# A change to a kernel

A Trainium2 kernel in Tile for eight cores. Each change is traced through the code before it is run; then its result is given, and at the end why.

## The inputs

From the reference program:

~~~python
kernel_name = 'mk_xattn_ffn_d1_seqx_r2_e02f20'
~~~

The reference program's inputs, by name, type and shape, before any split over the cores:

~~~text
x: bfloat16 [4, 1024, 1024]
ctx_512: bfloat16 [4, 1024, 256]
L0_xattn_W0: bfloat16 [8, 256, 128]
L0_xattn_a_self0: bfloat16 [8, 128]
L0_xattn_a_neigh0: bfloat16 [8, 128]
L0_xattn_b0: bfloat16 [8, 128]
L0_xattn_W1: bfloat16 [8, 1024, 128]
L0_xattn_a_self1: bfloat16 [8, 128]
L0_xattn_a_neigh1: bfloat16 [8, 128]
L0_xattn_b1: bfloat16 [8, 128]
L0_ffn_Wr: bfloat16 [1024, 1]
L0_ffn_br: bfloat16 [1]
L0_ffn_W1: bfloat16 [1024, 4096]
L0_ffn_b1: bfloat16 [4096]
L0_ffn_W2: bfloat16 [4096, 1024]
L0_ffn_b2: bfloat16 [1024]
~~~

## The kernel

This version passes the check below. Lines that stand in the diff are not repeated here, as marked.

~~~python
from contextlib import ExitStack
import numpy as np
from concourse import bass, mybir
from concourse.libnrt import PhysicalAddress, logical_to_physical_core_id, get_dma_mask_from_physical
from concourse.masks import make_identity
BF16 = mybir.dt.bfloat16
F32 = mybir.dt.float32
I32 = mybir.dt.int32
ALU = mybir.AluOpType
AF = mybir.ActivationFunctionType
AX = mybir.AxisListType
ET = mybir.EngineType
NARMS = 256
P = 128
D = 1024
EPS = 1e-5
MASK = 1e10
def input_shard_spec():
    return {}
def route(arm, rank):
    lg = arm.logical - arm.logical % 8 + rank
# ... lines 22 to 29 stand in the diff
    tab = np.zeros((8, P, 12), np.float32)
    for c in range(8):
        for t in range(4):
            n = c * 512 + t * 128 + np.arange(P)
            tab[c, :, t] = n // 64
            tab[c, :, 4 + t] = n % 64
        tab[c, :, 8:10] = (0.6 * 2.0 ** -23, 1e-30) if c % 2 else 0.0
    tab_d = nc.inline_tensor(tab, name="core_table")
    with tc.sbuf_pool(name="shared", bufs=1) as sh, tc.sbuf_pool(name="wts", bufs=1) as wp, \
            tc.sbuf_pool(name="work", bufs=1) as sb, tc.psum_pool(name="ps", bufs=1) as pp:
        f_rem = sh.tile([P, 4, D], BF16, name="f_rem")
        l_rem = sh.tile([P, 4], F32, name="l_rem")
        fx_rem = sh.tile([P, D + 10], BF16, name="fx_rem")
        r_rem = sh.tile([P, D], BF16, name="r_rem")
        rbox = sh.tile([P, 3, D + 2], BF16, name="rbox")
        inbox = [nc.dram_tensor(f"inbox{t}", [7, P, D], BF16) for t in range(4)]
        def psum(shape, dtype=F32):
            return pp.tile(shape, dtype, name="acc", tag="acc", bufs=4)
        pid = nc.sync.partition_id()
        half = pid % 2
        opid = nc.s_assert_within(pid + 1 - half * 2, 0, 7)
        stack = ExitStack()
        ep = stack.enter_context(tc.sbuf_pool(name="early", bufs=1))
        x_sb = sb.tile([P, 4, D], BF16, name="x_sb")
        def load_x(a, b):
            for k in range(2):
                nc.sync.dma_start(
                    out=x_sb[:, a:b, k * 512:(k + 1) * 512],
                    in_=x8[bass.ds(pid, 1), a * P:b * P, bass.ds((half if k == 0 else 1 - half) * 512, 512)].rearrange("c (t p) d -> p (c t) d", p=P))
        ctx_sb = ep.tile([P, 8, 256], BF16, name="ctx_sb")
        w0_sb = ep.tile([P, 2, D], BF16, name="w0_sb")
        b0_sb = ep.tile([P, 8], BF16, name="b0_sb")
        b1_sb = ep.tile([P, D], BF16, name="b1_sb")
        w1_sb = wp.tile([P, 8, 8, 128], BF16, name="w1_sb")
        w1_in = ins["L0_xattn_W1"][:, :, :].rearrange("h (p k) o -> p h (k o)", k=8)
        load_x(0, 1)
        load_x(1, 2)
        for k, i in ((0, pid), (1, opid)):
            nc.sync.dma_start(out=ctx_sb[:, 4 * k:4 * k + 4, :], in_=ctx8[bass.ds(i, 1), :, :].rearrange("c (t p) f -> p (c t) f", p=P))
        load_x(2, 4)
        for j in range(2):
            nc.sync.dma_start(out=w0_sb[:, j].rearrange("p (h o) -> p h o", h=8),
                              in_=ins["L0_xattn_W0"][:, :, :].rearrange("h (p j) o -> j p h o", j=2)[j])
        nc.sync.dma_start(out=b0_sb[:], in_=ins["L0_xattn_b0"][:, :].rearrange("h o -> (h o)").rearrange("(p k) -> p k", k=8))
        for h in range(0, 8, 4):
            nc.sync.dma_start(out=w1_sb[:, h:h + 4].rearrange("p h k o -> p h (k o)"), in_=w1_in[:, h:h + 4])
        nc.sync.dma_start(out=b1_sb[:], in_=ins["L0_xattn_b1"][:, :].rearrange("h o -> (h o)").partition_broadcast(P))
        tab_sb = wp.tile([P, 12], F32, name="tab_sb")
        nc.sync.dma_start(out=tab_sb[:], in_=tab_d[bass.ds(pid, 1), :, :].rearrange("c p f -> p (c f)"))
        wr_sb = wp.tile([P, D], BF16, name="wr_sb")
        nc.sync.dma_start(out=wr_sb[:], in_=ins["L0_ffn_Wr"][:, :].rearrange("d o -> (d o)").partition_broadcast(P))
        br_sb = wp.tile([P, 1], BF16, name="br_sb")
        nc.sync.dma_start(out=br_sb[:], in_=ins["L0_ffn_br"][:].partition_broadcast(P))
        b2_sb = wp.tile([1, D], BF16, name="b2_sb")
        nc.sync.dma_start(out=b2_sb[:], in_=ins["L0_ffn_b2"][:].unsqueeze(0))
        fb1_sb = wp.tile([16, P], BF16, name="fb1_sb")
        nc.sync.dma_start(out=fb1_sb[:], in_=ins["L0_ffn_b1"][bass.ds(half * 2048, 2048)].rearrange("(i p) -> i p", p=P))
        wf1 = wp.tile([P, 8, 2048], BF16, name="wf1")
        wf1_in = ins["L0_ffn_W1"][:, bass.ds(half * 2048, 2048)].rearrange("(k p) f -> p k f", p=P)
        wf2 = wp.tile([P, 16, D], BF16, name="wf2")
        wf2_in = ins["L0_ffn_W2"][bass.ds(half * 2048, 2048), :].rearrange("(k p) f -> p k f", p=P)
        def load_ffn(i, after):
            for dst, src, n in ((wf1, wf1_in, 2), (wf2, wf2_in, 4)):
                sl = slice(i * n, (i + 1) * n)
                nc.vector.tensor_copy(out=dst[0:1, sl, 0:1], in_=after[0:1, 0:1].unsqueeze(1).broadcast_to([1, n, 1]))
                nc.sync.dma_start(out=dst[:, sl, :], in_=src[:, sl, :])
        ident = wp.tile([P, P], BF16, name="ident")
        make_identity(nc, ident[:])
        ones_row = wp.tile([1, P], BF16, name="ones_row")
        nc.gpsimd.memset(ones_row[:], 1.0)
        mhalf = wp.tile([P, 1], F32, name="mhalf")
        nc.gpsimd.memset(mhalf[:], -0.5)
        diag8 = ep.tile([8, 8, P], BF16, name="diag8")
        nc.gpsimd.memset(diag8[:], 1.0)
        nc.gpsimd.affine_select(out=diag8[:], in_=diag8[:], pattern=[[1, 8], [0, P]], compare_op=ALU.is_equal,
                                fill=0.0, base=0, channel_multiplier=-1)
        warm = wp.tile([P, 512], BF16, name="warm")
        nc.vector.memset(warm[:], 0.0)
        tiny = wp.tile([P, 1], F32, name="tiny")
        nc.scalar.activation(out=tiny[:], in_=warm[:, 0:1], func=AF.Exp)
        def keep_warm(n, src=None):
            w_ps = psum([P, 512])
            for _ in range(n):
                nc.tensor.matmul(w_ps[:], lhsT=warm[:, 0:P], rhs=warm[:] if src is None else src, start=True, stop=True)
# ... lines 114 to 122 stand in the diff
                cc.wait_inc(sem, 16, acquire=[dst])
            at = sb.tile([P, 8, 512], BF16, name="at")
            f_own = sb.tile([P, 4, D], BF16, name="f_own")
            mv = wp.tile([P, 4, 2], F32, name="mv")
            mx = wp.tile([P, 4], F32, name="mx")
            sc = wp.tile([P, 4], F32, name="sc")
            ex, den, ca, hT = ([None] * 4 for _ in range(4))
            def mask(t):
                xt = x_sb[:, t, :]
# ... lines 132 to 217 stand in the diff
            ident32 = wp.tile([P, P], F32, name="ident32")
            make_identity(nc, ident32[:])
            ones32 = wp.tile([P, P], F32, name="ones32")
            nc.gpsimd.memset(ones32[:], 1.0)
            iota_s = wp.tile([P, P], F32, name="iota_s")
            nc.gpsimd.iota(iota_s[:], pattern=[[1, P]], base=0, channel_multiplier=0, allow_small_or_imprecise_dtypes=True)
            tie = wp.tile([P, 4, 512], BF16, name="tie")
            nc.gpsimd.memset(tie[:], -0.5)
            nc.gpsimd.affine_select(out=tie[:], in_=tie[:], pattern=[[-128, 4], [1, 512]], compare_op=ALU.is_ge,
                                    fill=0.5, base=0, channel_multiplier=-1)
            stack.close()
            lp = stack.enter_context(tc.sbuf_pool(name="late", bufs=1, reuse_waits="tile"))
            y_sb = lp.tile([P, 4, D], BF16, name="y_sb")
            base = lp.tile([P, 4, D], BF16, name="base")
            lg = lp.tile([P, 4], F32, name="lg")
# ... lines 233 to 239 stand in the diff
            bsc = lp.tile([P, 4], F32, name="bsc")
            bbi = lp.tile([P, 4], F32, name="bbi")
            z1 = [None] * 4
            def z1_part(t, src, j0, halves):
# ... lines 244 to 278 stand in the diff
                    r = arm.logical % 8
                    if r == 0:
                        cc.wait_inc(s_in[t], 3 * 16 + 4 * 8, acquire=[inbox[t][:, :, :]])
                    else:
                        cc.remote_dma(inbox[t][r - 1], base[:, t, :], remote_sem=s_in[t], **route(arm, 0))
                for arm in tc.SwitchCoreId([ET.SP], n=NARMS):
                    if arm.logical % 8 == 0:
                        nc.sync.dma_start(out=rows[t, 0], in_=base[:, t, :])
                        nc.sync.dma_start(out=rows[t, 1:8], in_=inbox[t][:, :, :])
            for t in range(2):
                z1[t] = psum([P, D])
                z1_part(t, f_own, 0, (0, 1))
# ... lines 291 to 364 stand in the diff
            b_ps = psum([P, D])
# ... lines 366 to 420 stand in the diff
                    done = []
                    def scatter(rows):
                        one = nc.gpsimd.indirect_dma_start(
                            out=out_rows, out_offset=bass.IndirectOffsetOnAxis(ap=rows[:, D:D + 2].bitcast(I32), axis=0),
                            in_=rows[:, 0:D], in_offset=None, bounds_check=4095, oob_is_err=False)
                        for d in done:
                            tc.declare_no_dep(one.ins, d, reason="disjoint rows")
                        done.append(one.ins)
                    scatter(r_sum[:])
                    cc.wait_inc(s_rb, 16 + 2 * 8, acquire=[rbox[:]])
                    for b in range(3):
                        scatter(rbox[:, b, :])
                elif r % 2 == 0:
                    cc.remote_dma(rbox[:, r // 2 - 1, :], r_sum[:], remote_sem=s_rb, **route(arm, 0))
            stack.close()
~~~

## The check

Each version is built for the chip and then run in the instruction-level simulator with its race detector on. The run must end, and the outputs must be finite and agree with the reference within bounds. A version can fail by a data race, a semaphore race, a deadlock, NaN or inf, wrong values, a read of memory that it has not written, or a refusal by the build. The simulator fills memory that was never written with NaN and refuses most reads of bytes that still belong to an earlier tile. Tile gives a tile its slot at its first write; tiles of one tag take their slots in the order in which the code first writes them, while other ready work may be reordered; a deadlock over slots is found when the kernel is built.

## Change 1, to the kernel above

~~~diff
--- before.py
+++ after.py
@@ -22,8 +22,14 @@
     ph = logical_to_physical_core_id(lg, arm.node_id_4 & 1, trn_type="TRN2")
     pa = PhysicalAddress.from_phys(ph)
     return dict(pid=pa.pnc, routing_id=pa.rid, dma_engine_mask=get_dma_mask_from_physical(arm.pa.phys, ph))
+class InOrder:
+    def __init__(self, tc, engine):
+        self.tc, self.engine = tc, engine
+    def __getattr__(self, name):
+        return lambda *args, **kw: self.tc.keep_in_program_order(getattr(self.engine, name)(*args, **kw))
 def kernel(tc, ins, outs):
     nc = tc.nc
+    ve, ac, pe = InOrder(tc, nc.vector), InOrder(tc, nc.scalar), InOrder(tc, nc.tensor)
     out_rows = outs[0][:, :, :].flatten_outer_dims()
     x8 = ins["x"][:, :, :].rearrange("b (h n) d -> (b h) n d", h=2)
     ctx8 = ins["ctx_512"][:, :, :].rearrange("b (h n) d -> (b h) n d", h=2)
@@ -114,9 +120,9 @@
         keep_warm(20)
         dpid = nc.vector.partition_id()
         dhalf = dpid % 2
-        with tc.collective(replica_groups=[list(range(8))], sems=12,
+        with tc.collective(replica_groups=[list(range(8))], sems=13,
                            shared_outs=[f_rem[:], l_rem[:], fx_rem[:], r_rem[:], rbox[:]] + [i[:, :, :] for i in inbox]) as cc:
-            s_f, s_in, (s_l, s_fx, s_r, s_rb) = cc.sems[0:4], cc.sems[4:8], cc.sems[8:12]
+            s_f, s_in, s_r, (s_l, s_fx, s_rb) = cc.sems[0:4], cc.sems[4:8], cc.sems[8:10], cc.sems[10:13]
             def swap(dst, src, sem):
                 for arm in tc.SwitchCoreId([ET.Pool], n=NARMS):
                     cc.remote_dma(dst, src, remote_sem=sem, **route(arm, (arm.logical % 8) ^ 1))
@@ -132,86 +138,86 @@
                 tt = slice(t, t + 1)
                 st = sb.tile([P, 2, 6], F32, name="st", bufs=2)
                 for c in range(2):
-                    tc.keep_in_program_order(nc.vector.bn_stats(out=st[:, c, :], in_=xt[:, c * 512:(c + 1) * 512]))
-                nc.vector.bn_aggr(out=mv[:, t, :], in_=st[:].rearrange("p a b -> p (a b)"))
-                nc.vector.tensor_scalar(out=sc[:, tt], in0=mv[:, t, 1:2], scalar1=EPS, scalar2=None, op0=ALU.add)
+                    ve.bn_stats(out=st[:, c, :], in_=xt[:, c * 512:(c + 1) * 512])
+                ve.bn_aggr(out=mv[:, t, :], in_=st[:].rearrange("p a b -> p (a b)"))
+                ve.tensor_scalar(out=sc[:, tt], in0=mv[:, t, 1:2], scalar1=EPS, scalar2=None, op0=ALU.add)
                 nc.gpsimd.tensor_tensor(out=sc[:, tt], in0=sc[:, tt], in1=mhalf[:], op=ALU.pow)
                 m1 = ep.tile([P, 512], BF16, name="m1", bufs=2)
-                tc.keep_in_program_order(nc.vector.tensor_tensor(out=m1[:], in0=xt[:, 0:512], in1=xt[:, 512:1024], op=ALU.max))
-                nc.vector.tensor_tensor(out=m1[:, 0:256], in0=m1[:, 0:256], in1=m1[:, 256:512], op=ALU.max)
-                nc.vector.tensor_reduce(out=mx[:, tt], in_=m1[:, 0:256], axis=AX.X, op=ALU.max)
+                ve.tensor_tensor(out=m1[:], in0=xt[:, 0:512], in1=xt[:, 512:1024], op=ALU.max)
+                ve.tensor_tensor(out=m1[:, 0:256], in0=m1[:, 0:256], in1=m1[:, 256:512], op=ALU.max)
+                ve.tensor_reduce(out=mx[:, tt], in_=m1[:, 0:256], axis=AX.X, op=ALU.max)
                 dd = ep.tile([P, D], BF16, name="dd", bufs=2)
-                nc.vector.tensor_scalar(out=dd[:], in0=xt, scalar1=mx[:, tt], scalar2=MASK, op0=ALU.subtract, op1=ALU.mult)
-                ex[t] = ep.tile([P, D], BF16, name="ex", bufs=2)
-                den[t] = sb.tile([P, 1], F32, name="den", bufs=2)
-                nc.scalar.activation(out=ex[t][:], in_=dd[:], func=AF.Exp, scale=sc[:, tt], accum_out=den[t][:])
+                ve.tensor_scalar(out=dd[:], in0=xt, scalar1=mx[:, tt], scalar2=MASK, op0=ALU.subtract, op1=ALU.mult)
+                ex[t] = ep.tile([P, D], BF16, name="ex", bufs=4)
+                den[t] = sb.tile([P, 1], F32, name="den", bufs=4)
+                ac.activation(out=ex[t][:], in_=dd[:], func=AF.Exp, scale=sc[:, tt], accum_out=den[t][:])
             def spread(t):
-                nc.vector.reciprocal(out=den[t][:], in_=den[t][:])
+                ve.reciprocal(out=den[t][:], in_=den[t][:])
                 dgn = sb.tile([P, P], BF16, name="dgn", bufs=2)
-                nc.vector.tensor_scalar(out=dgn[:], in0=ident[:], scalar1=den[t][:], scalar2=None, op0=ALU.mult)
+                ve.tensor_scalar(out=dgn[:], in0=ident[:], scalar1=den[t][:], scalar2=None, op0=ALU.mult)
                 at_ps = psum([P, 8, P])
                 for j in range(8):
-                    nc.tensor.matmul(at_ps[:, j, :], lhsT=ex[t][:, j * P:(j + 1) * P], rhs=dgn[:], start=True, stop=True)
-                nc.scalar.copy(out=at[:, :, t * P:(t + 1) * P], in_=at_ps[:])
+                    pe.matmul(at_ps[:, j, :], lhsT=ex[t][:, j * P:(j + 1) * P], rhs=dgn[:], start=True, stop=True)
+                ac.copy(out=at[:, :, t * P:(t + 1) * P], in_=at_ps[:])
             def gather_ctx(t):
                 c_ps = psum([P, 2, P])
                 for f in range(2):
                     for j in range(8):
-                        nc.tensor.matmul(c_ps[:, f, :], lhsT=ctx_sb[:, j, f::2], rhs=at[:, j, t * P:(t + 1) * P], start=j == 0, stop=j == 7)
+                        pe.matmul(c_ps[:, f, :], lhsT=ctx_sb[:, j, f::2], rhs=at[:, j, t * P:(t + 1) * P], start=j == 0, stop=j == 7)
                 ca[t] = ep.tile([P, 2, P], BF16, name="ca", bufs=2)
-                nc.scalar.copy(out=ca[t][:], in_=c_ps[:])
+                ac.copy(out=ca[t][:], in_=c_ps[:])
             def hidden(t):
                 z_ps = psum([P, 8, P])
                 for c in range(2):
                     ks = slice(4 * c, 4 * c + 4)
-                    nc.tensor.matmul(z_ps[:, ks, :].rearrange("p k n -> p (k n)"), lhsT=b0_t[:], rhs=diag8[:, ks, :].rearrange("c k n -> c (k n)"),
+                    pe.matmul(z_ps[:, ks, :].rearrange("p k n -> p (k n)"), lhsT=b0_t[:], rhs=diag8[:, ks, :].rearrange("c k n -> c (k n)"),
                                      start=True, stop=False)
                     for k in range(4 * c, 4 * c + 4):
                         for f in range(2):
-                            nc.tensor.matmul(z_ps[:, k, :], lhsT=w0_sb[:, f, k::8], rhs=ca[t][:, f, :], start=False, stop=k % 4 == 3 and f == 1)
+                            pe.matmul(z_ps[:, k, :], lhsT=w0_sb[:, f, k::8], rhs=ca[t][:, f, :], start=False, stop=k % 4 == 3 and f == 1)
                 hT[t] = ep.tile([P, 8, P], BF16, name="hT", bufs=2)
                 for c in range(2):
                     ks = slice(4 * c, 4 * c + 4)
                     zf = z_ps[:, ks, :].rearrange("p k n -> p (k n)")
                     e0 = sb.tile([P, 512], F32, name="e0h", bufs=3)
-                    nc.scalar.activation(out=e0[:], in_=zf, func=AF.Exp)
-                    nc.vector.tensor_scalar(out=e0[:], in0=e0[:], scalar1=1.0, scalar2=-1.0, op0=ALU.min, op1=ALU.add)
-                    nc.vector.tensor_tensor(out=hT[t][:, ks, :].rearrange("p k n -> p (k n)"), in0=zf, in1=e0[:], op=ALU.max)
+                    ac.activation(out=e0[:], in_=zf, func=AF.Exp)
+                    ve.tensor_scalar(out=e0[:], in0=e0[:], scalar1=1.0, scalar2=-1.0, op0=ALU.min, op1=ALU.add)
+                    ve.tensor_tensor(out=hT[t][:, ks, :].rearrange("p k n -> p (k n)"), in0=zf, in1=e0[:], op=ALU.max)
             def feat(t):
                 f_ps = psum([P, D])
                 for c in range(2):
                     cs = slice(c * 512, (c + 1) * 512)
                     for k in range(8):
-                        nc.tensor.matmul(f_ps[:, cs], lhsT=hT[t][:, k, :], rhs=w1_sb[:, 4 * c:4 * c + 4, k, :], start=k == 0, stop=k == 7)
-                nc.vector.tensor_tensor(out=f_own[:, t, :], in0=f_ps[:], in1=b1_sb[:], op=ALU.add)
+                        pe.matmul(f_ps[:, cs], lhsT=hT[t][:, k, :], rhs=w1_sb[:, 4 * c:4 * c + 4, k, :], start=k == 0, stop=k == 7)
+                ve.tensor_tensor(out=f_own[:, t, :], in0=f_ps[:], in1=b1_sb[:], op=ALU.add)
             def send_feat(t):
                 swap(f_rem[:, t, :], f_own[:, t, :], s_f[t])
                 load_ffn(t, f_own[:, t, :])
+            b0_ps = psum([8, P], BF16)
+            pe.transpose(out=b0_ps[:], in_=b0_sb[:], identity=ident[:])
+            b0_t = ep.tile([8, P], BF16, name="b0_t")
             mask(0)
             mask(1)
-            b0_ps = psum([8, P], BF16)
-            nc.tensor.transpose(out=b0_ps[:], in_=b0_sb[:], identity=ident[:])
-            b0_t = ep.tile([8, P], BF16, name="b0_t")
-            nc.vector.tensor_copy(out=b0_t[:], in_=b0_ps[:])
+            ve.tensor_copy(out=b0_t[:], in_=b0_ps[:])
             spread(0)
             gather_ctx(0)
             mask(2)
             spread(1)
+            mask(3)
             hidden(0)
             gather_ctx(1)
-            mask(3)
             spread(2)
+            hidden(1)
             feat(0)
-            hidden(1)
             gather_ctx(2)
             spread(3)
             send_feat(0)
+            hidden(2)
             feat(1)
-            hidden(2)
             gather_ctx(3)
             send_feat(1)
+            hidden(3)
             feat(2)
-            hidden(3)
             send_feat(2)
             feat(3)
             send_feat(3)
@@ -233,7 +239,7 @@
             acc = lp.tile([P, 4, 8], F32, name="sums")
             swr = lp.tile([P, 2], F32, name="swr")
             junk2 = lp.tile([P, D], BF16, name="junk2", bufs=1)
-            nc.vector.tensor_scalar(out=junk2[:], in0=wr_sb[:], scalar1=1.0, scalar2=0.0, op0=ALU.mult, op1=ALU.add, accum_out=swr[:, 0:1])
+            ve.tensor_scalar(out=junk2[:], in0=wr_sb[:], scalar1=1.0, scalar2=0.0, op0=ALU.mult, op1=ALU.add, accum_out=swr[:, 0:1])
             nm = lp.tile([P, 4], F32, name="nm")
             vs = lp.tile([P, 4], F32, name="vs")
             rs = lp.tile([P, 4], F32, name="rs")
@@ -244,35 +250,43 @@
                 for c in halves:
                     cs = slice(c * 512, (c + 1) * 512)
                     for j in range(4):
-                        nc.tensor.matmul(z1[t][:, cs], lhsT=at[:, j0 + j, t * P:(t + 1) * P], rhs=src[:, j, cs],
+                        pe.matmul(z1[t][:, cs], lhsT=at[:, j0 + j, t * P:(t + 1) * P], rhs=src[:, j, cs],
                                          start=j0 + j == 0, stop=j0 + j == 7)
+            x1 = [None] * 4
             def tail(t):
                 tt = slice(t, t + 1)
                 e1 = sb.tile([P, D], F32, name="e0", bufs=2)
-                x1 = lp.tile([P, D], F32, name="x1", bufs=2)
+                x1[t] = lp.tile([P, D], F32, name="x1", bufs=2)
                 junk = lp.tile([P, D], BF16, name="junk", bufs=2)
                 for c in range(2):
                     cs = slice(c * 512, (c + 1) * 512)
-                    nc.scalar.activation(out=e1[:, cs], in_=z1[t][:, cs], func=AF.Exp)
-                    nc.vector.scalar_tensor_tensor(out=e1[:, cs], in0=e1[:, cs], scalar=1.0,
+                    ac.activation(out=e1[:, cs], in_=z1[t][:, cs], func=AF.Exp)
+                for c in range(2):
+                    cs = slice(c * 512, (c + 1) * 512)
+                    ve.scalar_tensor_tensor(out=e1[:, cs], in0=e1[:, cs], scalar=1.0,
                                                    in1=x_sb[:, t, bass.ds((dhalf if c == 0 else 1 - dhalf) * 512, 512)], op0=ALU.min, op1=ALU.add)
-                    nc.vector.scalar_tensor_tensor(out=x1[:, cs], in0=z1[t][:, cs], scalar=0.0, in1=e1[:, cs], op0=ALU.max, op1=ALU.add,
+                    ve.scalar_tensor_tensor(out=x1[t][:, cs], in0=z1[t][:, cs], scalar=0.0, in1=e1[:, cs], op0=ALU.max, op1=ALU.add,
                                                    accum_out=acc[:, t, c:c + 1])
-                    nc.scalar.activation(out=junk[:, cs], in_=x1[:, cs], func=AF.Square, accum_out=acc[:, t, 2 + c:3 + c])
-                    nc.vector.scalar_tensor_tensor(out=junk2[:, cs], in0=x1[:, cs], scalar=1.0, in1=wr_sb[:, cs], op0=ALU.mult, op1=ALU.mult,
+                    ac.activation(out=junk[:, cs], in_=x1[t][:, cs], func=AF.Square, accum_out=acc[:, t, 2 + c:3 + c])
+                    ve.scalar_tensor_tensor(out=junk2[:, cs], in0=x1[t][:, cs], scalar=1.0, in1=wr_sb[:, cs], op0=ALU.mult, op1=ALU.mult,
                                                    accum_out=acc[:, t, 4 + c:5 + c])
-                nc.vector.tensor_scalar(out=nm[:, tt], in0=acc[:, t, 0:1], scalar1=acc[:, t, 1:2], scalar2=-1.0 / D, op0=ALU.add, op1=ALU.mult)
-                nc.vector.tensor_scalar(out=acc[:, t, 6:7], in0=nm[:, tt], scalar1=nm[:, tt], scalar2=EPS, op0=ALU.mult, op1=ALU.subtract)
-                nc.vector.tensor_tensor(out=vs[:, tt], in0=acc[:, t, 2:3], in1=acc[:, t, 3:4], op=ALU.add)
-                nc.vector.scalar_tensor_tensor(out=vs[:, tt], in0=vs[:, tt], scalar=1.0 / D, in1=acc[:, t, 6:7], op0=ALU.mult, op1=ALU.subtract)
+                ve.tensor_scalar(out=nm[:, tt], in0=acc[:, t, 0:1], scalar1=acc[:, t, 1:2], scalar2=-1.0 / D, op0=ALU.add, op1=ALU.mult)
+                ve.tensor_scalar(out=acc[:, t, 6:7], in0=nm[:, tt], scalar1=nm[:, tt], scalar2=EPS, op0=ALU.mult, op1=ALU.subtract)
+                ve.tensor_tensor(out=vs[:, tt], in0=acc[:, t, 2:3], in1=acc[:, t, 3:4], op=ALU.add)
+                ve.scalar_tensor_tensor(out=vs[:, tt], in0=vs[:, tt], scalar=1.0 / D, in1=acc[:, t, 6:7], op0=ALU.mult, op1=ALU.subtract)
+                ve.tensor_scalar(out=vs[:, tt], in0=vs[:, tt], scalar1=EPS, scalar2=None, op0=ALU.max)
                 nc.gpsimd.tensor_tensor(out=rs[:, tt], in0=vs[:, tt], in1=mhalf[:], op=ALU.pow)
-                nc.vector.tensor_tensor(out=acc[:, t, 7:8], in0=acc[:, t, 4:5], in1=acc[:, t, 5:6], op=ALU.add)
-                nc.vector.scalar_tensor_tensor(out=acc[:, t, 7:8], in0=nm[:, tt], scalar=swr[:, 0:1], in1=acc[:, t, 7:8], op0=ALU.mult, op1=ALU.add)
-                nc.vector.scalar_tensor_tensor(out=lg[:, tt], in0=acc[:, t, 7:8], scalar=rs[:, tt], in1=br_sb[:], op0=ALU.mult, op1=ALU.add)
-                nc.vector.tensor_scalar(out=bsc[:, tt], in0=rs[:, tt], scalar1=1.0, scalar2=None, op0=ALU.add)
-                nc.vector.tensor_scalar(out=bbi[:, tt], in0=nm[:, tt], scalar1=rs[:, tt], scalar2=-1.0, op0=ALU.mult, op1=ALU.add)
-                nc.vector.tensor_scalar(out=y_sb[:, t, :], in0=x1[:], scalar1=nm[:, tt], scalar2=rs[:, tt], op0=ALU.add, op1=ALU.mult)
-                nc.scalar.activation(out=base[:, t, :], in_=x1[:], func=AF.Identity, scale=bsc[:, tt], bias=bbi[:, tt])
+                ve.tensor_tensor(out=acc[:, t, 7:8], in0=acc[:, t, 4:5], in1=acc[:, t, 5:6], op=ALU.add)
+                ve.scalar_tensor_tensor(out=acc[:, t, 7:8], in0=nm[:, tt], scalar=swr[:, 0:1], in1=acc[:, t, 7:8], op0=ALU.mult, op1=ALU.add)
+                ve.scalar_tensor_tensor(out=lg[:, tt], in0=acc[:, t, 7:8], scalar=rs[:, tt], in1=br_sb[:], op0=ALU.mult, op1=ALU.add)
+            def y_rows(t):
+                tt = slice(t, t + 1)
+                ve.tensor_scalar(out=y_sb[:, t, :], in0=x1[t][:], scalar1=nm[:, tt], scalar2=rs[:, tt], op0=ALU.add, op1=ALU.mult)
+            def base_rows(t):
+                tt = slice(t, t + 1)
+                ve.tensor_scalar(out=bsc[:, tt], in0=rs[:, tt], scalar1=1.0, scalar2=None, op0=ALU.add)
+                ve.tensor_scalar(out=bbi[:, tt], in0=nm[:, tt], scalar1=rs[:, tt], scalar2=-1.0, op0=ALU.mult, op1=ALU.add)
+                ac.activation(out=base[:, t, :], in_=x1[t][:], func=AF.Identity, scale=bsc[:, tt], bias=bbi[:, tt])
             def ship_base(t):
                 rows = out_rows.rearrange("(s t p) d -> t s p d", t=4, p=P)
                 for arm in tc.SwitchCoreId([ET.Pool], n=NARMS):
@@ -291,74 +305,82 @@
             z1_part(0, f_rem, 4, (0, 1))
             tail(0)
             z1_part(1, f_rem, 4, (0, 1))
+            y_rows(0)
+            base_rows(0)
             tail(1)
+            ship_base(0)
             z1[2] = psum([P, D])
             z1_part(2, f_own, 0, (0, 1))
             z1_part(2, f_rem, 4, (0, 1))
+            y_rows(1)
+            base_rows(1)
             tail(2)
-            ship_base(0)
+            ship_base(1)
             z1[3] = psum([P, D])
             for c in range(2):
                 z1_part(3, f_own, 0, (c,))
                 z1_part(3, f_rem, 4, (c,))
+            y_rows(2)
+            base_rows(2)
             tail(3)
             swap(l_rem[:], lg[:], s_l)
             nlg = lp.tile([P, 4], F32, name="nlg")
-            nc.vector.tensor_scalar(out=nlg[:], in0=lg[:], scalar1=-1.0, scalar2=None, op0=ALU.mult)
+            ve.tensor_scalar(out=nlg[:], in0=lg[:], scalar1=-1.0, scalar2=None, op0=ALU.mult)
             lgq = lp.tile([P, 4], F32, name="lgq")
-            nc.vector.scalar_tensor_tensor(out=lgq[:], in0=lg[:], scalar=-1.0, in1=lg[:], op0=ALU.mult, op1=ALU.max)
-            nc.vector.tensor_scalar(out=lgq[:], in0=lgq[:], scalar1=tab_sb[:, 8:9], scalar2=None, op0=ALU.mult)
-            nc.vector.scalar_tensor_tensor(out=lgq[:], in0=lg[:], scalar=tab_sb[:, 9:10], in1=lgq[:], op0=ALU.subtract, op1=ALU.subtract)
+            ve.scalar_tensor_tensor(out=lgq[:], in0=lg[:], scalar=-1.0, in1=lg[:], op0=ALU.mult, op1=ALU.max)
+            ve.tensor_scalar(out=lgq[:], in0=lgq[:], scalar1=tab_sb[:, 8:9], scalar2=None, op0=ALU.mult)
+            ve.scalar_tensor_tensor(out=lgq[:], in0=lg[:], scalar=tab_sb[:, 9:10], in1=lgq[:], op0=ALU.subtract, op1=ALU.subtract)
             sg = lp.tile([P, 4], F32, name="sg")
             q = lp.tile([P, 2, 4], F32, name="q")
             def logit_row(src, name):
                 dg = lp.tile([P, 4, P], F32, name=name)
-                nc.vector.tensor_tensor(out=dg[:], in0=ident32[:].unsqueeze(1).broadcast_to([P, 4, P]),
+                ve.tensor_tensor(out=dg[:], in0=ident32[:].unsqueeze(1).broadcast_to([P, 4, P]),
                                         in1=src[:].unsqueeze(2).broadcast_to([P, 4, P]), op=ALU.mult)
                 row = psum([P, 512])
-                nc.tensor.matmul(row[:], lhsT=ones32[:], rhs=dg[:].rearrange("p a b -> p (a b)"), start=True, stop=True)
+                pe.matmul(row[:], lhsT=ones32[:], rhs=dg[:].rearrange("p a b -> p (a b)"), start=True, stop=True)
                 return row
             row = logit_row(lg, "dg0")
+            y_rows(3)
             row_sb = lp.tile([P, 512], F32, name="row_sb")
-            nc.scalar.copy(out=row_sb[:], in_=row[:])
+            ac.copy(out=row_sb[:], in_=row[:])
             for t in range(4):
                 tt = slice(t, t + 1)
                 junk = lp.tile([P, D], BF16, name="junk", bufs=2)
-                nc.scalar.activation(out=junk[:, 0:512], in_=row[:], func=AF.Sign, bias=nlg[:, tt], accum_out=sg[:, tt])
-                nc.vector.scalar_tensor_tensor(out=junk2[:, 0:512], in0=row_sb[:], scalar=lg[:, tt], in1=tie[:, t, :],
+                ac.activation(out=junk[:, 0:512], in_=row[:], func=AF.Sign, bias=nlg[:, tt], accum_out=sg[:, tt])
+                ve.scalar_tensor_tensor(out=junk2[:, 0:512], in0=row_sb[:], scalar=lg[:, tt], in1=tie[:, t, :],
                                                op0=ALU.is_equal, op1=ALU.mult, accum_out=q[:, 0, tt])
+            base_rows(3)
             cols5 = lp.tile([P, 4, 5], BF16, name="cols5")
             left = lp.tile([P, 4], F32, name="left")
-            nc.vector.tensor_copy(out=cols5[:, :, 0], in_=lg[:])
-            nc.vector.tensor_tensor(out=left[:], in0=lg[:], in1=cols5[:, :, 0], op=ALU.subtract)
-            nc.vector.tensor_copy(out=cols5[:, :, 1], in_=left[:])
-            nc.vector.tensor_tensor(out=cols5[:, :, 2], in0=left[:], in1=cols5[:, :, 1], op=ALU.subtract)
-            nc.vector.tensor_copy(out=cols5[:, :, 3], in_=tab_sb[:, 0:4])
-            nc.vector.tensor_copy(out=cols5[:, :, 4], in_=tab_sb[:, 4:8])
+            ve.tensor_copy(out=cols5[:, :, 0], in_=lg[:])
+            ve.tensor_tensor(out=left[:], in0=lg[:], in1=cols5[:, :, 0], op=ALU.subtract)
+            ve.tensor_copy(out=cols5[:, :, 1], in_=left[:])
+            ve.tensor_tensor(out=cols5[:, :, 2], in0=left[:], in1=cols5[:, :, 1], op=ALU.subtract)
+            ve.tensor_copy(out=cols5[:, :, 3], in_=tab_sb[:, 0:4])
+            ve.tensor_copy(out=cols5[:, :, 4], in_=tab_sb[:, 4:8])
             rk = lp.tile([P, 4], F32, name="rk")
-            nc.vector.tensor_scalar(out=rk[:], in0=sg[:], scalar1=0.5, scalar2=256.0, op0=ALU.mult, op1=ALU.add)
-            nc.vector.tensor_tensor(out=rk[:], in0=rk[:], in1=q[:, 0, :], op=ALU.add)
+            ve.tensor_scalar(out=rk[:], in0=sg[:], scalar1=0.5, scalar2=256.0, op0=ALU.mult, op1=ALU.add)
+            ve.tensor_tensor(out=rk[:], in0=rk[:], in1=q[:, 0, :], op=ALU.add)
             row = logit_row(l_rem, "dg1")
             keep_warm(6)
             sel = lp.tile([P, 4, P], BF16, name="sel")
             for t in range(4):
                 tt = slice(t, t + 1)
-                nc.vector.tensor_scalar(out=junk2[:, 512:1024], in0=row[:], scalar1=lgq[:, tt], scalar2=0.0,
+                ve.tensor_scalar(out=junk2[:, 512:1024], in0=row[:], scalar1=lgq[:, tt], scalar2=0.0,
                                         op0=ALU.is_gt, op1=ALU.add, accum_out=q[:, 1, tt])
-                nc.vector.tensor_scalar(out=sel[:, t, :], in0=iota_s[:], scalar1=q[:, 1, tt], scalar2=rk[:, tt],
+                ve.tensor_scalar(out=sel[:, t, :], in0=iota_s[:], scalar1=q[:, 1, tt], scalar2=rk[:, tt],
                                         op0=ALU.subtract, op1=ALU.is_equal)
-            ship_base(1)
             fx_own = lp.tile([P, D + 10], BF16, name="fx_own")
             sc_ps = psum([P, 5])
             for t in range(4):
-                nc.tensor.matmul(sc_ps[:], lhsT=sel[:, t, :], rhs=cols5[:, t, :], start=t == 0, stop=t == 3)
+                pe.matmul(sc_ps[:], lhsT=sel[:, t, :], rhs=cols5[:, t, :], start=t == 0, stop=t == 3)
             fx_ps = psum([P, 8, P])
             for k in range(8):
                 for t in range(4):
-                    nc.tensor.matmul(fx_ps[:, k, :], lhsT=y_sb[:, t, k * P:(k + 1) * P], rhs=sel[:, t, :], start=t == 0, stop=t == 3)
-            nc.vector.tensor_copy(out=fx_own[:, D:D + 10].bitcast(F32), in_=sc_ps[:])
-            nc.scalar.copy(out=fx_own[:, 512:1024], in_=fx_ps[:, 4:8, :].rearrange("p a b -> p (a b)"))
-            nc.vector.tensor_copy(out=fx_own[:, 0:512], in_=fx_ps[:, 0:4, :].rearrange("p a b -> p (a b)"))
+                    pe.matmul(fx_ps[:, k, :], lhsT=y_sb[:, t, k * P:(k + 1) * P], rhs=sel[:, t, :], start=t == 0, stop=t == 3)
+            ve.tensor_copy(out=fx_own[:, D:D + 10].bitcast(F32), in_=sc_ps[:])
+            ac.copy(out=fx_own[:, 512:1024], in_=fx_ps[:, 4:8, :].rearrange("p a b -> p (a b)"))
+            ve.tensor_copy(out=fx_own[:, 0:512], in_=fx_ps[:, 0:4, :].rearrange("p a b -> p (a b)"))
             swap(fx_rem[:], fx_own[:], s_fx)
             ship_base(2)
             ship_base(3)
@@ -366,55 +388,58 @@
             for c in range(2):
                 cs = slice(c * 512, (c + 1) * 512)
                 for t in range(4):
-                    nc.tensor.matmul(b_ps[:, cs], lhsT=sel[:, t, :], rhs=base[:, t, cs], start=t == 0, stop=t == 3)
+                    pe.matmul(b_ps[:, cs], lhsT=sel[:, t, :], rhs=base[:, t, cs], start=t == 0, stop=t == 3)
             bs = lp.tile([P, D], F32, name="bs")
-            nc.vector.tensor_copy(out=bs[:], in_=b_ps[:])
+            ve.tensor_copy(out=bs[:], in_=b_ps[:])
             fb1_ps = psum([P, 16], BF16)
-            nc.tensor.transpose(out=fb1_ps[:], in_=fb1_sb[:], identity=ident[0:16, 0:16])
+            pe.transpose(out=fb1_ps[:], in_=fb1_sb[:], identity=ident[0:16, 0:16])
             fb1 = lp.tile([P, 16], F32, name="fb1")
-            nc.vector.tensor_copy(out=fb1[:], in_=fb1_ps[:])
+            ve.tensor_copy(out=fb1[:], in_=fb1_ps[:])
             b2h = lp.tile([1, D], BF16, name="b2h")
-            nc.vector.tensor_scalar(out=b2h[:], in0=b2_sb[:], scalar1=0.5, scalar2=None, op0=ALU.mult)
+            ve.tensor_scalar(out=b2h[:], in0=b2_sb[:], scalar1=0.5, scalar2=None, op0=ALU.mult)
             fx = lp.tile([P, 8, P], BF16, name="fx")
-            nc.vector.tensor_tensor(out=fx[:].rearrange("p a b -> p (a b)"), in0=fx_own[:, 0:D], in1=fx_rem[:, 0:D], op=ALU.add)
+            ve.tensor_tensor(out=fx[:].rearrange("p a b -> p (a b)"), in0=fx_own[:, 0:D], in1=fx_rem[:, 0:D], op=ALU.add)
             scs = lp.tile([P, 5], F32, name="scs")
-            nc.vector.tensor_tensor(out=scs[:], in0=fx_own[:, D:D + 10].bitcast(F32), in1=fx_rem[:, D:D + 10].bitcast(F32), op=ALU.add)
+            ve.tensor_tensor(out=scs[:], in0=fx_own[:, D:D + 10].bitcast(F32), in1=fx_rem[:, D:D + 10].bitcast(F32), op=ALU.add)
             ls = lp.tile([P, 1], F32, name="ls")
-            nc.vector.tensor_scalar(out=ls[:], in0=scs[:, 0:1], scalar1=scs[:, 1:2], scalar2=scs[:, 2:3], op0=ALU.add, op1=ALU.add)
+            ve.tensor_scalar(out=ls[:], in0=scs[:, 0:1], scalar1=scs[:, 1:2], scalar2=scs[:, 2:3], op0=ALU.add, op1=ALU.add)
             top_ps = psum([P, 1])
-            nc.tensor.matmul(top_ps[:], lhsT=ones32[0:1, :], rhs=ls[0:1, :], start=True, stop=True)
+            pe.matmul(top_ps[:], lhsT=ones32[0:1, :], rhs=ls[0:1, :], start=True, stop=True)
             ntop = lp.tile([P, 1], F32, name="ntop")
-            nc.vector.tensor_scalar(out=ntop[:], in0=top_ps[:], scalar1=-1.0, scalar2=None, op0=ALU.mult)
+            ve.tensor_scalar(out=ntop[:], in0=top_ps[:], scalar1=-1.0, scalar2=None, op0=ALU.mult)
             es = lp.tile([P, 1], F32, name="es")
-            nc.scalar.activation(out=es[:], in_=ls[:], func=AF.Exp, bias=ntop[:])
+            ac.activation(out=es[:], in_=ls[:], func=AF.Exp, bias=ntop[:])
             tot_ps = psum([P, 1])
-            nc.tensor.matmul(tot_ps[:], lhsT=ones32[:], rhs=es[:], start=True, stop=True)
+            pe.matmul(tot_ps[:], lhsT=ones32[:], rhs=es[:], start=True, stop=True)
             rw = lp.tile([P, 1], F32, name="rw")
-            nc.vector.reciprocal(out=rw[:], in_=tot_ps[:])
-            nc.vector.tensor_tensor(out=rw[:], in0=rw[:], in1=es[:], op=ALU.mult)
+            ve.reciprocal(out=rw[:], in_=tot_ps[:])
+            ve.tensor_tensor(out=rw[:], in0=rw[:], in1=es[:], op=ALU.mult)
             r_sum = lp.tile([P, D + 2], BF16, name="r_sum")
-            nc.vector.scalar_tensor_tensor(out=r_sum[:, D:D + 2].bitcast(I32), in0=scs[:, 3:4], scalar=64.0, in1=scs[:, 4:5],
+            ve.scalar_tensor_tensor(out=r_sum[:, D:D + 2].bitcast(I32), in0=scs[:, 3:4], scalar=64.0, in1=scs[:, 4:5],
                                            op0=ALU.mult, op1=ALU.add)
             hid = lp.tile([P, 16, P], BF16, name="hid")
             o_ps = psum([P, D])
-            for c in range(2):
-                cs = slice(c * 512, (c + 1) * 512)
-                nc.tensor.matmul(o_ps[:, cs], lhsT=ones_row[:], rhs=b2h[:, cs], start=True, stop=False)
             for g in range(2):
                 g_ps = psum([P, 8, P])
                 for q8 in range(8):
                     i = g * 8 + q8
                     for k in range(8):
-                        nc.tensor.matmul(g_ps[:, q8, :], lhsT=wf1[:, k, i * P:(i + 1) * P], rhs=fx[:, k, :], start=k == 0, stop=k == 7)
-                    nc.scalar.activation(out=hid[:, i, :], in_=g_ps[:, q8, :], func=AF.Gelu, bias=fb1[:, i:i + 1])
-            for i in range(16):
-                for c in range(2):
-                    cs = slice(c * 512, (c + 1) * 512)
-                    nc.tensor.matmul(o_ps[:, cs], lhsT=hid[:, i, :], rhs=wf2[:, i, cs], start=False, stop=i == 15)
+                        pe.matmul(g_ps[:, q8, :], lhsT=wf1[:, k, i * P:(i + 1) * P], rhs=fx[:, k, :], start=k == 0, stop=k == 7)
+                    ac.activation(out=hid[:, i, :], in_=g_ps[:, q8, :], func=AF.Gelu, bias=fb1[:, i:i + 1])
             r_own = lp.tile([P, D], BF16, name="r_own")
-            nc.vector.scalar_tensor_tensor(out=r_own[:], in0=o_ps[:], scalar=rw[:], in1=bs[:], op0=ALU.mult, op1=ALU.add)
-            swap(r_rem[:], r_own[:], s_r)
-            nc.vector.tensor_tensor(out=r_sum[:, 0:D], in0=r_own[:], in1=r_rem[:], op=ALU.add)
+            for c in range(2):
+                cs = slice(c * 512, (c + 1) * 512)
+                pe.matmul(o_ps[:, cs], lhsT=ones_row[:], rhs=b2h[:, cs], start=True, stop=False)
+                for i in range(16):
+                    pe.matmul(o_ps[:, cs], lhsT=hid[:, i, :], rhs=wf2[:, i, cs], start=False, stop=i == 15)
+                ve.scalar_tensor_tensor(out=r_own[:, cs], in0=o_ps[:, cs], scalar=rw[:], in1=bs[:, cs], op0=ALU.mult, op1=ALU.add)
+                for arm in tc.SwitchCoreId([ET.Pool], n=NARMS):
+                    r = arm.logical % 8
+                    if r % 2:
+                        cc.remote_dma(r_rem[:, cs], r_own[:, cs], remote_sem=s_r[c], **route(arm, r - 1))
+                    else:
+                        cc.wait_inc(s_r[c], 16, acquire=[r_rem[:, cs]])
+                ve.tensor_tensor(out=r_sum[:, cs], in0=r_own[:, cs], in1=r_rem[:, cs], op=ALU.add)
             for arm in tc.SwitchCoreId([ET.Pool], n=NARMS):
                 r = arm.logical % 8
                 if r == 0:
~~~

### Trace

1. Hunks in order.
- 22: adds `InOrder`; `ve`, `ac`, `pe` wrap the vector, scalar and tensor engines in `tc.keep_in_program_order`.
- 114: `sems=13`; `s_r` becomes two semaphores, `cc.sems[8:10]`, followed by three others.
- 132: engine calls are wrapped; `ex` and `den` go from 2 to 4 buffers; the `b0_ps` transpose moves ahead of `mask(0)`; the mask/spread/hidden/feat order changes.
- 233, 244: `x1` becomes a list; `tail` is split into `tail`, `y_rows`, `base_rows`; `vs` gets a `max` with EPS.
- 291: `y_rows`, `base_rows` and `ship_base` are placed between tails.
- 366: `o_ps` is written after both `g_ps`; the output is made in halves; `swap(r_rem[:], r_own[:], s_r)` becomes a one-way send per half.

2. Semaphores. The slices 0:4, 4:8, 8:10, 10:13 hold 4 + 4 + 2 + 3 = 13 entries, and the last unpacks into three names. Each index is distinct. `s_r[0]` and `s_r[1]` each receive one transfer, from rank r+1, and the wait is for 16, the same full count that `swap` uses. Neither half can satisfy the other's wait.

3. Does in-order issue close a cycle over the early slots? A cycle needs a tile whose slot is released only by a later instruction.
- `ca` (2): `gather_ctx(2)` needs `ca[0]` free, and `hidden(0)` stands earlier. `gather_ctx(3)` needs `hidden(1)`, also earlier.
- `hT` (2): `hidden(2)` needs `feat(0)`, directly above `gather_ctx(2)`. `hidden(3)` follows `feat(1)`.
- `dd` (2): `mask(2)` needs the Exp of tile 0, `mask(3)` that of tile 1; both precede.
- `ex`, `den` (4): four tiles, no reuse, so `mask(3)` before `spread(2)` is safe.
- `dgn`, `m1`, `st`: each is used up inside one function call.
No cycle arises here.

4. PSUM tag `acc`: four slots of two banks, eight in all. `b0_ps` is written early and read by `ve.tensor_copy(out=b0_t[:], in_=b0_ps[:])` after `mask(1)`; no other new `acc` tile stands between. Its input `b0_sb` is loaded by DMA and `ident` is made earlier. `b0_t` is written before `hidden(0)` reads it. Later, `z1[0]` and `z1[1]` open together, `z1[2]` follows `tail(0)`, `z1[3]` follows `tail(1)` and `tail(2)`, so at most a few are live and their readers precede any fifth claim. `o_ps` is now first written after the second `g_ps`; all g readers are `ac.activation` calls above it.

5. Space. `ex` adds two tiles of 1024 × 2 = 2048 bytes, 4 KiB per partition, and `den` a few bytes, in `early`. By the printed tiles `early` is around 32 KiB against nearly twice that for `late`, which takes over after `stack.close()` and does not grow. The peak remains the later phase.

6. Does `x1` with two buffers survive the split? `tail(2)` claims `x1[0]`'s slot; its last readers, `y_rows(0)` and `base_rows(0)`, stand before `tail(1)`. `tail(3)` needs `x1[1]`, whose readers stand before `tail(2)`. `y_rows(3)` and `base_rows(3)` use `x1[3]`, not overwritten later. `y_sb[:, 3]` is written before the `fx_ps` matmuls; `base[:, 3]` before `ship_base(3)` and the `b_ps` matmuls. `nm` and `rs` columns come from the matching tail.

7. Does an earlier `ship_base` stall Pool across cores? Rank 0 waits in `ship_base(0)` for the other seven. They need their own feature swaps, and `base_rows(0)` depends on all of `f_rem`; all four `send_feat` calls stand before `ship_base(0)`, so rank 0 has already sent its features. `ship_base(1)` likewise asks only for tiles the peers produce without rank 0. The remaining `pow` on Pool is only delayed.

8. The `vs` clamp is an SBUF fp32 immediate on VectorE, legal, and with a variance already containing EPS it changes nothing beyond rounding.

9. The output halves. For c = 0, columns 0:512 occupy one bank; the bias matmul has `start=True`, sixteen follow with `stop=i == 15`. VectorE reads that bank while TensorE writes c = 1 in the other. The Trainium skill states that collisions arise within one bank and quadrant, so different banks run clean. `start` for c = 1 clears only its own bank's bits. No conflict.

10. Wait order between partners: rank 0's VectorE blocks on `r_sum` c = 0 until rank 1's `r_own` c = 0 arrives. Rank 1's `r_own` c = 0 waits on nothing from rank 0, and rank 1 then proceeds to c = 1. No deadlock.

11. Who writes `r_rem` on each rank? The removed `swap` had every arm send to `(arm.logical % 8) ^ 1`, so all eight received. The new arms read: `if r % 2: cc.remote_dma(r_rem[:, cs], r_own[:, cs], ..., **route(arm, r - 1))`, else `cc.wait_inc(...)`. Rank 1 writes rank 0, 3 writes 2, 5 writes 4, 7 writes 6. Ranks 1, 3, 5, 7 receive nothing.

12. Who reads it? `ve.tensor_tensor(out=r_sum[:, cs], in0=r_own[:, cs], in1=r_rem[:, cs], op=ALU.add)` stands outside the switch, so it executes on all eight cores. On rank 1, c = 0, it reads 128 × 512 bf16 values of `r_rem`. Is there any other writer? `r_rem` is allocated in `shared`, listed in `shared_outs`, and otherwise appears only in these lines; no memset fills it, and the listing and diff together cover the body. The bytes were never written on odd ranks.

13. Does the unused result excuse it? Odd ranks match neither `r == 0` nor `r % 2 == 0` afterwards, so their `r_sum` never reaches the output. Hence final values on even ranks would be right. The read itself still takes place, delivers the NaN fill, and is among the listed failures.

14. Weighing. Slots, semaphores, banks and cross-core waits close. The certain fault, on every schedule, is the odd ranks' read of `r_rem` at c = 0. It should be met as a read of unwritten memory; the NaN it puts into `r_sum` is its consequence, and an alternative label for the same event. The forecast is G.

Verdict before the run: it reads memory that it has not written, or goes out of bounds (chance of passing: 12 in 100).

### Result

The version read memory that it had not written, or went out of bounds.

~~~text
concourse.bass_interp.WorkerFailure: Worker process crashed during simulation: 2 (exit code 1), 4 (exit code 1), 6 (exit code 1), 8 (exit code 1)
Worker 2 raised RuntimeError: Attempt to read data for sbuf tensor r_rem_109 (id: 9) accessed memory that's uninitialized
(The other workers' errors are in this exception's `raised`, and on stderr.)
~~~

## Trying a fix

Steps 11 and 12 found it. The message names `r_rem_109`, and workers 2, 4, 6 and 8 fit ranks 1, 3, 5 and 7. Only even ranks receive, so only their arm may read `r_rem`. Moving the add there keeps the one-way send.

~~~diff
--- before.py
+++ after.py
@@ -440,5 +440,5 @@
                     else:
                         cc.wait_inc(s_r[c], 16, acquire=[r_rem[:, cs]])
-                ve.tensor_tensor(out=r_sum[:, cs], in0=r_own[:, cs], in1=r_rem[:, cs], op=ALU.add)
+                        nc.gpsimd.tensor_tensor(out=r_sum[:, cs], in0=r_own[:, cs], in1=r_rem[:, cs], op=ALU.add)
             for arm in tc.SwitchCoreId([ET.Pool], n=NARMS):
                 r = arm.logical % 8
~~~

Odd ranks no longer read `r_rem` and never use `r_sum[:, 0:D]`; even ranks add after the 16 of each half. All operands lie in SBUF, so Pool may add them. Pool now waits inside the even arm, but the odd sender needs nothing from it by then, so no cycle arises. No space or count changes. The remaining risk is a dependency carried from these arms into the last switch, or a fault that the early stop hid. Chance of passing: 85 in 100.

The patched version passed the check.

The run confirms that the odd ranks' add was the fault and that nothing else in the version fails the check; the patched version was not run on a chip. The patch cures it: no core reads `r_rem` without receiving it, and the one-way send by halves stays. It takes the add off VectorE, out of `ve`'s program order, and makes Pool wait for each half. Calling `swap` per half would also mend it, but would give up the one-way send.

## Why change 1 failed

The deciding rule, that VectorE may not read unwritten SBUF, is the check's, and it applies even where the result is dropped. Before the change `swap` sent to `(arm.logical % 8) ^ 1`, so all eight copies of `r_rem` were filled. On odd ranks the join after the switch pads the count announced by the even arms, which lets the add run but supplies no data. By the code a chip would add stale bytes there and discard the sum (not run on a chip).

The trace in hindsight. Steps 11 and 12 decided it. Step 13 rightly saw that the odd ranks' result is unused, but it and step 14 have the read deliver NaN into `r_sum`; the simulator stopped at the read.

Step 10 is right that rank 0's add waits for rank 1's half, since the add reads the acquired `r_rem`. It is false in "Rank 1's `r_own` c = 0 waits on nothing from rank 0": `r_own` depends on `fx`, which adds `fx_rem`, and rank 0 sends that. Rank 0 sends it earlier, so the conclusion of no deadlock holds, and it holds as well for the patched version, where Pool does the waiting.

Step 7 is false: "Rank 0 waits in `ship_base(0)` for the other seven". Its `wait_inc` holds no engine; later accesses to `inbox[0]` wait, here the SP copy into `rows[t, 1:8]`. So the `pow` on Pool is not delayed by that wait either. It is also false that `ship_base(1)` asks only for tiles made without rank 0: rank 1's base rows depend on `f_rem`, which rank 0 fills. Rank 0 sends its features earlier, so no cycle follows.

The patched version's pass shows that the closed doubts on slots, semaphores and banks did not fail in the build or the simulator. Step 5 rested on rough sums and misplaced `den`: it is an `sb.tile`, so its few added bytes are in the `work` pool, not in `early`.

To carry over. When a two-way exchange becomes one-way, check every read of the receive buffer that stands outside the per-core switch: the cores that no longer receive still execute it, even if their result is unused.
